# A change to a kernel

A Trainium2 kernel in raw Bass. Each change is traced through the code before it is run; then its result is given, and at the end why.

## The inputs

From the reference program:

~~~python
kernel_name = 'mk_rec_standalone_d1_rec_r8_8636de'
_drawn_inputs = setup_inputs
def setup_inputs(seed: int=0):
    np.random.seed(seed)
    _w = jnp.asarray
    def _rec_inputs():
        import jax
        import jax.numpy as jnp
        _rk = jax.random.key(seed)
        r_bottom_output = -0.000185639 + 0.999941 * jax.random.normal(jax.random.fold_in(_rk, 1), (2048, 27, 128), jnp.float32)
        return r_bottom_output
    r_bottom_output = _rec_inputs()
    def _L0_rec_setup():
        import jax, jax.numpy as jnp
        import numpy as np
        BATCH, NUM_INPUTS, EMB = (4096, 27, 128)
        TOP_SIZES = [1024, 1024, 512, 256, 1]
        INPUT_DIMS = NUM_INPUTS * (NUM_INPUTS - 1) // 2 + EMB + 1
        _TRIL_R, _TRIL_C = np.tril_indices(NUM_INPUTS, k=-1)
        key = jax.random.key(seed)
        ks = jax.random.split(key, 12)
        inp = {'bottom_output': jax.random.normal(ks[0], (BATCH, NUM_INPUTS, EMB), jnp.float32)}
        dims = [INPUT_DIMS] + TOP_SIZES
        for i in range(5):
            fan_in, fan_out = (dims[i], dims[i + 1])
            W = jax.random.normal(ks[1 + 2 * i], (fan_out, fan_in), jnp.float32) * np.sqrt(2.0 / (fan_in + fan_out))
            b = jax.random.normal(ks[2 + 2 * i], (fan_out,), jnp.float32) * np.sqrt(1.0 / fan_out)
            if i == 0:
                W = W.at[:, -1].set(0.0)
            inp[f'W{i}'] = W
            inp[f'b{i}'] = b
        return inp
    _L0_rec_all = _L0_rec_setup()
    _L0_rec_in = {k: v for k, v in _L0_rec_all.items() if k in ('W0', 'b0', 'W1', 'b1', 'W2', 'b2', 'W3', 'b3', 'W4', 'b4')}
    del _L0_rec_all
    return {'r_bottom_output': r_bottom_output, 'L0_rec_W0': _L0_rec_in['W0'], 'L0_rec_b0': _L0_rec_in['b0'], 'L0_rec_W1': _L0_rec_in['W1'], 'L0_rec_b1': _L0_rec_in['b1'], 'L0_rec_W2': _L0_rec_in['W2'], 'L0_rec_b2': _L0_rec_in['b2'], 'L0_rec_W3': _L0_rec_in['W3'], 'L0_rec_b3': _L0_rec_in['b3'], 'L0_rec_W4': _L0_rec_in['W4'], 'L0_rec_b4': _L0_rec_in['b4']}
def setup_inputs(seed=0):
    import zlib
    import numpy as np
    out = dict(_drawn_inputs(seed))
    spreads = {}
    factors = {'L0_rec_b0': 8.0, 'L0_rec_b1': 8.0, 'L0_rec_b2': 4.431}
    for name, (base, spread) in spreads.items():
        noise = np.random.default_rng([zlib.crc32(name.encode()), seed]).standard_normal(out[name].shape)
        drawn = base * np.exp(spread * noise) if base else spread * noise
        out[name] = jnp.asarray(drawn.astype(out[name].dtype))
    for name, factor in factors.items():
        out[name] = (out[name] * factor).astype(out[name].dtype)
    return out
~~~

## The kernel

This version passes the check below. Parts that the changes do not touch are left out, as marked.

~~~python
import numpy as np
import concourse.bass as bass
from concourse import mybir
from contextlib import ExitStack
BATCH, INPUTS, EMB = 2048, 27, 128
SIZES = [1024, 1024, 512, 256]
P = 128
CHUNK = 512
CHUNKS = BATCH // CHUNK
SUB = 128
SUBS = CHUNK // SUB
GROUP = 4
QUAD = P // GROUP
SLICE_GROUPS = 8
HALF_GROUPS = SLICE_GROUPS // 2
SCOLS = SLICE_GROUPS * GROUP * INPUTS
EVEN = INPUTS + INPUTS % 2
GCOLS = GROUP * EVEN
USED = (GROUP - 1) * QUAD + INPUTS
BANK = 512
SLICES_SUB = SUB // (GROUP * SLICE_GROUPS)
SLICES = SUBS * SLICES_SUB
HALVES = 2 * SLICES
SQUARES = ((1, 12), (2, 6), (4, 3))
CORNERS = (8, 3)
ENDS = INPUTS - 25
DIAG = QUAD + 1
PAIR_SLOTS = sum(n * side * side for n, side in SQUARES + (CORNERS,)) + INPUTS * ENDS
PAIR_OPS = len(SQUARES) + 2
PAIR_TILES = 3
PAIRS_TILE = PAIR_SLOTS // PAIR_TILES
assert PAIR_SLOTS == PAIR_TILES * PAIRS_TILE and PAIRS_TILE < P
KT0 = 1 + PAIR_TILES
ZERO_ROW = PAIRS_TILE
XSLOTS = 4
KT1, KT2, KT3 = SIZES[0] // P, SIZES[1] // P, SIZES[2] // P
MT0, MT1, MT2, MT3 = (s // P for s in SIZES)
TILES = MT0 + MT1 + MT2 + MT3
LOAD = 1024
W0_LOADS = KT0
W2_LOADS = KT2 * SIZES[2] // LOAD
assert SIZES[0] == KT1 * P == KT3 * SIZES[3] == LOAD and MT1 % 2 == 0 and SLICES % XSLOTS == 0
def slot_pairs():
    slots = []
    for n, side in SQUARES:
        slots += [(2 * side * b + i, 2 * side * b + side + 1 + j)
                  for b in range(n) for i in range(side) for j in range(side)]
    n, side = CORNERS
    slots += [(side * b + i, side * b + 1 + j) for b in range(n) for i in range(side) for j in range(side)]
    slots += [(i, INPUTS - ENDS + j) for i in range(INPUTS) for j in range(ENDS)]
    return slots
# ... lines 52 to 63 left out
def rec_program(nc, x_t, x0_t, w0, w1, w2, w3, w4, biases, b4, out):
    f32, f32r = mybir.dt.float32, mybir.dt.float32r
    ALU = mybir.AluOpType
    ACT = mybir.ActivationFunctionType
    ctx = ExitStack()
    with ctx:
        def sb(name, shape, dt=f32):
            return ctx.enter_context(nc.sbuf_tensor(name, shape, dt))
        def sem(name):
            return ctx.enter_context(nc.semaphore(name))
        with nc.sbuf_tensor("w0raw", [P, KT0, SIZES[0]], f32) as w0raw, \
                nc.sbuf_tensor("w2raw", [P, KT2 * SIZES[2]], f32) as w2raw, \
                nc.sbuf_tensor("w3raw", [P, KT3 * SIZES[3]], f32) as w3raw:
# ... lines 77 to 82 left out
        w1_parts = nc.dram_tensor("w1_parts", [MT1, P, 2, KT1 * P], f32, kind="Internal").ap()
# ... lines 84 to 88 left out
        ident = sb("ident", [P, P])
        xraw = sb("xraw", [P, XSLOTS, SCOLS])
        with nc.sbuf_tensor("xpad", [P, 2 * XSLOTS, SLICE_GROUPS * GROUP, QUAD], f32) as xpad:
            pass
        xs = sb("xs", [P, XSLOTS, 2, SLICE_GROUPS * GROUP, QUAD], f32r)
        x0raw = sb("x0raw", [P, CHUNK])
        grams2 = sb("grams2", [P, 2, SLICE_GROUPS, 2, INPUTS])
        grams = sb("grams", [P, SUB // GROUP, INPUTS])
        turned = sb("turned", [P, INPUTS, QUAD])
        pairs = sb("pairs", [P, PAIR_TILES * PAIRS_TILE])
        featH, featL = sb("featH", [P, KT0, CHUNK], f32r), sb("featL", [P, KT0, CHUNK], f32r)
        h1h, h1l = sb("h1h", [P, MT0, CHUNK], f32r), sb("h1l", [P, MT0, CHUNK], f32r)
        h2h, h2l = sb("h2h", [P, 2, CHUNK], f32r), sb("h2l", [P, 2, CHUNK], f32r)
        act_out = sb("act_out", [P, 2, CHUNK])
        y = stage[0:1, :, :].rearrange("o a b -> o (a b)")
        H3 = MT0 - MT2
        work = ctx.enter_context(nc.psum_tensor("work", [P, 2, BANK], f32))
        acc = ctx.enter_context(nc.psum_tensor("acc", [P, 4, BANK], f32))
        gps = ctx.enter_context(nc.psum_tensor("gps", [P, 2, BANK], f32))
        small_in = sem("small_in")
        w0_in = [sem(f"w0_in{n}") for n in range(W0_LOADS)]
        w2_in, w3_in = [sem(f"w2_in{n}") for n in range(W2_LOADS)], sem("w3_in")
        w_in = [sem(f"w_in{i}") for i in range(2)]
        x_in = [sem(f"x_in{i}") for i in range(XSLOTS)]
        x0_in = sem("x0_in")
        ident_zero, ident_done, zero_done = sem("ident_zero"), sem("ident_done"), sem("zero_done")
        table_in = sem("table_in")
        xpads_zero, pads_done = sem("xpads_zero"), sem("pads_done")
        w0_hi, w0_done = sem("w0_hi"), sem("w0_done")
        w1_hi, w1_done = sem("w1_hi"), sem("w1_done")
        w2_hi, w2_done = sem("w2_hi"), sem("w2_done")
        w3_hi, w3_done = sem("w3_hi"), sem("w3_done")
        w1_kept = [sem(f"w1_kept{i}") for i in range(2)]
        w1_in = [sem(f"w1_in{i}") for i in range(2)]
        w4_hi, w4_done = sem("w4_hi"), sem("w4_done")
        xpad_done = sem("xpad_done")
        xh_done, xl_done = sem("xh_done"), sem("xl_done")
        gram_done, grams_out, half_sums = sem("gram_done"), sem("grams_out"), sem("half_sums")
        turned_done, pairs_done = sem("turned_done"), sem("pairs_done")
        pairs_t, pairs_hi, pairs_lo = sem("pairs_t"), sem("pairs_hi"), sem("pairs_lo")
        dense_hi, dense_done = sem("dense_hi"), sem("dense_done")
        left_done, left_relu = sem("left_done"), sem("left_relu")
        left_hi, left_split = sem("left_hi"), sem("left_split")
        tile_done, relu_done = sem("tile_done"), sem("relu_done")
        hi_done, split_done = sem("hi_done"), sem("split_done")
        logits_done, y_done, out_done = sem("logits_done"), sem("y_done"), sem("out_done")
        def ge(eng, s, value):
            if not (isinstance(value, int) and value <= 0):
                eng.wait_ge(s, value)
        def at_first(c):
            return isinstance(c, int) and c == 0
        def by_sample(buf, p):
            return buf[:, p % XSLOTS, :].rearrange("p (b n) -> p b n", n=INPUTS)
        def w0_piece(buf, n):
            width = SIZES[0] // W0_LOADS
            return buf[:, :, n * width:(n + 1) * width]
        def w2_part(buf, n):
            return buf[:, n * LOAD:(n + 1) * LOAD]
        def parts(g, p):
            return SLICES * (g - 1) + p + 1
        def kept(m):
            return 16 * (m // 2 + 1)
        def refilled(c, m):
            return 16 * (MT1 // 2 * (c - 1) + m // 2 + 1)
        EARLY = 2
        def nth(c, layer, m, more=True):
            if layer == 0 and m < EARLY:
                return m if at_first(c) else TILES * c + (m - EARLY if m == 0 else m)
            first = {0: 0, 1: MT0, 2: MT0 + MT1, 3: MT0 + MT1 + MT2 + (1 if more else 0)}
            return TILES * c + first[layer] + m
        def slot(layer, m, more=True):
            return nth(0, layer, m, more) % 2 if (layer, m) != (0, 1) else 1
        L0_STEPS = KT0 * (MT0 - EARLY)
        L1_STEPS = KT1 * MT1
        STEPS = L0_STEPS + L1_STEPS + MT2 * KT2
        TURN_BEHIND = 10
        def plan(starts, gap, last):
            half_at, turn_at, step = {}, {}, None
            for h in range(HALVES):
                step = starts[h] if h < len(starts) else step + 3
                sub, behind = divmod(h - 1 - TURN_BEHIND, 2 * SLICES_SUB)
                if behind == 0 and sub >= 0:
                    turn_at[step] = sub
                    step += gap
                half_at[step] = h
            turn_at[last] = SUBS - 1
            assert sorted(turn_at.values()) == list(range(SUBS)) and max(half_at) < last < STEPS
            return half_at, turn_at
        plans = [plan([3, 8, 13, 18, 23], 2, STEPS - 2)] + [plan([1], 3, STEPS - 6)] * (CHUNKS - 2) + [({}, {})]
        def before(c, step):
            half_at, turn_at = plans[c]
            return (sum(x < step for x in half_at), sum(x < step for x in turn_at))
        LEFT, RIGHT = slice(0, CHUNK // 2), slice(CHUNK // 2, CHUNK)
        SMALL_AFTER = 9
        W0_AFTER = [5, 7, 8, 10]
        W0_HI_AFTER = [4, 7, 9, 11]
        W4_AT = 12
        WARM = 15
        TRANSPOSE_AT = SLICES_SUB + 2
        LAST_TURN = 4
        def columns(c):
            return RIGHT if at_first(c) else slice(0, CHUNK)
        AHEAD = XSLOTS - 1
        def loads_at(m):
            return range(2 * m + 2 * XSLOTS + 2, min(2 * m + 2 * XSLOTS + 4, SLICES))
        def pair_bank(first):
            return acc[:, 2, :] if first else gps[:, 0, :]
        def first_banks(p):
            banks = gps[:, :, :], acc[:, 0:2, :], work[:, :, :]
            return banks[p % 3]
        def banks_used(p):
            return p - 3
        def first_grams(s):
            return grams2[:, :, :, :, :].rearrange("p a g t n -> p (a g t) n") if s % 2 else grams[:, :, :]
        block = ctx.enter_context(nc.Block())
        W1_AT = {38: 2, 50: 3, 62: 4, 74: 5, 86: 6, 98: 7}
        W2_AT = {34: 0, 54: 1, 78: 2, 102: 3}
        W3_AT = 106
        assert all(L0_STEPS + KT1 + (KT1 + MT2) * (m - 2) < at < L0_STEPS + KT1 + (KT1 + MT2) * (m - 1) - MT2
                   for at, m in W1_AT.items())
        def interleave(c, on_half, on_turn, on_tile, after_tile, on_step=lambda step: None):
            half_at, turn_at = plans[c]
            step = 0
            def passed(steps):
                nonlocal step
                for step in range(step, step + steps):
                    if step in half_at:
                        on_half(half_at[step])
                    if step in turn_at:
                        on_turn(turn_at[step])
                    on_step(step)
                step += 1
            for m in range(EARLY, MT0):
                passed(KT0)
                on_tile(0, m)
            for m in range(MT1):
                passed(KT1)
                on_tile(1, m)
                if m:
                    passed(MT2)
                after_tile(m)
            passed(MT2)
        @block.sync
        def _(sp):
            def load_x(g, p):
                n = SLICES * g + p
                if isinstance(g, int) and n < SLICES + XSLOTS:
                    ge(sp, xpad_done, n - XSLOTS + 1)
                elif p < XSLOTS:
                    sp.wait_ge(gram_done, 2 * (n - XSLOTS + 1))
                else:
                    sp.wait_ge(xl_done, parts(g, p - XSLOTS))
                sp.dma_start(xraw[:, p % XSLOTS, :], x_t[n, :, :]).then_inc(x_in[p % XSLOTS], 16)
            def load_x0(g):
                ge(sp, dense_done, g)
                sp.dma_start(x0raw[:, :], x0_t[g, :, :]).then_inc(x0_in, 16)
            def load_w1(m):
                if m >= 2:
                    sp.wait_ge(w1_done, m - 1)
                sp.dma_start(stage[:, m % 2, :], w1[m, :, :]).then_inc(w_in[m % 2], 16)
            def keep_w1(m):
                sp.wait_ge(w1_done, m + 1)
                sp.dma_start(w1_parts[m, :, :, :], w1s[:, m % 2, :, :].bitcast(f32)).then_inc(w1_kept[m % 2], 16)
            def refill_w1(c, m):
                sp.wait_ge(w1_kept[m % 2], kept(m))
                sp.wait_ge(tile_done, nth(c, 1, m - 2) + 1 if m >= 2 else nth(c - 1, 1, MT1 - 2 + m) + 1)
                sp.dma_start(w1s[:, m % 2, :, :].bitcast(f32), w1_parts[m, :, :, :]).then_inc(w1_in[m % 2], 16)
            for p in range(SLICES):
                load_x(0, p)
                if p == SMALL_AFTER:
                    sp.dma_start(bias[:, :], biases).then_inc(small_in, 16)
                    sp.dma_start(w4raw[:, :, :], w4).then_inc(small_in, 16)
                    sp.dma_start(bias4[:, :], b4.to_broadcast([P, 1])).then_inc(small_in, 16)
                if p in W0_AFTER:
                    n = W0_AFTER.index(p)
                    sp.dma_start(w0_piece(w0raw, n), w0_piece(w0.rearrange("k p m -> p k m"), n)).then_inc(w0_in[n], 16)
                if p == W0_AFTER[0] + 1:
                    load_x0(0)
            for p in range(2):
                load_x(1, p)
            for m in range(2):
                load_w1(m)
            for p in range(2, XSLOTS):
                load_x(1, p)
            for n in range(W2_LOADS):
                sp.dma_start(w2_part(w2raw, n), w2[n, :, :]).then_inc(w2_in[n], 16)
            sp.dma_start(w3raw[:, :], w3).then_inc(w3_in, 16)
            load_x0(1)
            def body(c):
                more, later = c + 1 < CHUNKS, c + 2 < CHUNKS
                for m in range(2 if c else 0):
                    refill_w1(c, m)
                if c == 0:
                    x_before_keep = {0: (4, 5), 1: (6, 7, 8), 2: (9, 10), 3: (11, 12), 4: (13, 14), 5: (15,)}
                elif more:
                    for p in range(XSLOTS, 2 * XSLOTS + 2):
                        load_x(c + 1, p)
                for m in range(MT1):
                    if c == 0:
                        for p in x_before_keep.get(m, ()):
                            load_x(c + 1, p)
                        keep_w1(m)
                        if m + 2 < MT1:
                            load_w1(m + 2)
                    else:
                        if m + 2 < MT1:
                            refill_w1(c, m + 2)
                        for p in loads_at(m) if more else []:
                            load_x(c + 1, p)
                    if later and m == 3:
                        load_x0(c + 2)
                if later:
                    for p in range(XSLOTS):
                        load_x(c + 2, p)
            for c in range(CHUNKS):
                body(c)
            sp.wait_ge(y_done, CHUNKS)
            sp.dma_start(out.rearrange("(o p) t -> o (p t)", o=1), y[:, :]).then_inc(out_done, 16)
            sp.wait_ge(out_done, 16)
        @block.gpsimd
        def _(pool):
            pool.memset(ident[:, :], 0.0).then_inc(ident_zero, 1)
            pool.wait_ge(ident_zero, 1)
            pool.affine_select(out=ident[:, :], in_=ident[:, :], compare_op=ALU.not_equal, fill=1.0, base=0,
                               pattern=[[-1, P]], channel_multiplier=1).then_inc(ident_done, 1)
        @block.scalar
        def _(act):
            def grams_from_psum(g, h):
                n = HALVES * g + h
                act.wait_ge(gram_done, n + 1)
                if h % 2 == 0 and h >= 4:
                    act.wait_ge(half_sums, SLICES * (g - 1) + h // 2 - 1)
                at = h % 2 * HALF_GROUPS
                for q in range(GROUP):
                    rows = slice(q * QUAD, min((q + 1) * QUAD, USED))
                    src = gps[rows].rearrange("p b (g w) -> p (b g) w", w=2 * P)[:, :, 0:2 * GCOLS]
                    src = src.rearrange("p g (t c) -> p g t c", c=GCOLS)
                    last = act.activation(grams2[rows, h // 2 % 2, at:at + HALF_GROUPS, :, :],
                                          src[:, :, :, q * EVEN:q * EVEN + INPUTS], ACT.Copy)
                last.then_inc(grams_out, 1)
            def first_from_psum(p):
                act.wait_ge(gram_done, 2 * (p + 1))
# ... lines 331 to 334 left out
                for q in range(GROUP):
# ... lines 336 to 339 left out
                    last = act.activation(dst, src[:, :, :, q * INPUTS:(q + 1) * INPUTS], ACT.Copy)
                last.then_inc(grams_out, 2)
            def pairs_hi_part(g, s, first=False):
                act.wait_ge(pairs_t, SUBS * g + s + 1)
                dst = featH[0:PAIRS_TILE, 1:KT0, s * SUB:(s + 1) * SUB]
                src = pair_bank(first)[0:PAIRS_TILE, 0:PAIR_TILES * SUB].rearrange("p (t b) -> p t b", b=SUB)
                act.activation(dst, src, ACT.Copy).then_inc(pairs_hi, 1)
            def relu(c, layer, m, bank, more=True):
                n, row = nth(c, layer, m, more), [0, MT0, MT0 + MT1, MT0 + MT1 + MT2][layer] + m
                act.wait_ge(tile_done, n + 1)
                ge(act, split_done, n - 1)
                cols = columns(c) if layer == 0 else slice(0, CHUNK)
                act.activation(act_out[:, slot(layer, m, more), cols], bank[:, cols], ACT.Relu,
                               bias=bias[:, row:row + 1]).then_inc(relu_done, 1)
            def relu_left(m):
                act.wait_ge(left_done, m + 1)
                ge(act, left_split, m - 1)
                act.activation(act_out[:, m % 2, LEFT], work[:, m % 2, LEFT], ACT.Relu, bias=bias[:, m:m + 1])\
                   .then_inc(left_relu, 1)
            def w0_hi_part(n):
                act.wait_ge(w0_in[n], 16)
                act.activation(w0_piece(w0h, n), w0_piece(w0raw, n), ACT.Copy).then_inc(w0_hi, 1)
            def w2_hi_part(n):
                act.wait_ge(w2_in[n], 16)
                act.activation(w2_part(w2h, n), w2_part(w2raw, n), ACT.Copy).then_inc(w2_hi, 1)
            def w3_hi_part():
                act.wait_ge(w3_in, 16)
                act.activation(w3h[:, :], w3raw[:, :], ACT.Copy).then_inc(w3_hi, 1)
            def w1_hi_part(m):
                act.wait_ge(w_in[m % 2], kept(m))
                if m >= 2:
                    act.wait_ge(tile_done, nth(0, 1, m - 2) + 1)
                    act.wait_ge(w1_kept[m % 2], kept(m - 2))
                act.activation(w1s[:, m % 2, 0, :], stage[:, m % 2, :], ACT.Copy).then_inc(w1_hi, 1)
# ... lines 374 to 377 left out
            for p in range(SLICES):
                first_from_psum(p)
                if p >= TRANSPOSE_AT and (p - TRANSPOSE_AT) % SLICES_SUB == 0:
                    pairs_hi_part(0, (p - TRANSPOSE_AT) // SLICES_SUB, True)
                if p in W0_HI_AFTER:
                    w0_hi_part(W0_HI_AFTER.index(p))
                if p == W4_AT:
                    act.wait_ge(small_in, 48)
                    act.activation(w4s[:, :, 0:1], w4raw[:, :, :], ACT.Copy).then_inc(w4_hi, 1)
            for m in range(MT0):
                if m == LAST_TURN:
                    pairs_hi_part(0, SUBS - 1, True)
                relu_left(m)
                if m in (3, 5):
                    w1_hi_part(m // 2 - 1)
            def body(c, more):
                def on_half(h):
                    if more:
                        grams_from_psum(c + 1, h)
                def on_turn(s):
                    if more:
                        pairs_hi_part(c + 1, s)
                def on_tile(layer, m):
                    relu(c, layer, m, work[:, m % 2, :])
                def after_tile(m):
                    pass
                def on_step(step):
                    if c == 0 and step in W1_AT:
                        w1_hi_part(W1_AT[step])
                    if c == 0 and step in W2_AT:
                        w2_hi_part(W2_AT[step])
                    if c == 0 and step == W3_AT:
                        w3_hi_part()
                interleave(c, on_half, on_turn, on_tile, after_tile, on_step)
                for m in range(MT2):
                    relu(c, 2, m, acc[:, m, :])
                if more:
                    relu(c + 1, 0, 0, work[:, 0, :])
                for m in range(MT3):
                    relu(c, 3, m, acc[:, m, :], more)
                if more:
                    relu(c + 1, 0, 1, work[:, 1, :])
            for m in range(EARLY):
                relu(0, 0, m, work[:, m, :])
            for c in range(CHUNKS):
                body(c, c + 1 < CHUNKS)
        @block.vector
        def _(dve):
            for i in range(XSLOTS):
                dve.memset(xpad[:, 2 * i:2 * i + 2, :, INPUTS:], 0.0).then_inc(xpads_zero, 1)
            def input_parts(g, p):
                n = SLICES * g + p
                hi, lo = xs[:, p % XSLOTS, 0, :, 0:INPUTS], xs[:, p % XSLOTS, 1, :, 0:INPUTS]
                dve.wait_ge(x_in[p % XSLOTS], 16 * (SLICES // XSLOTS * g + p // XSLOTS + 1))
                ge(dve, gram_done, 2 * (n - XSLOTS + 1))
                dve.tensor_copy(hi, by_sample(xraw, p)).then_inc(xh_done, 1)
                dve.wait_ge(xh_done, parts(g, p))
                dve.tensor_tensor(lo, by_sample(xraw, p), hi.bitcast(f32), ALU.subtract).then_inc(xl_done, 1)
            def dense_parts(g):
                dve.wait_ge(x0_in, 16 * (g + 1))
                dve.tensor_copy(featH[:, 0, :], x0raw[:, :]).then_inc(dense_hi, 1)
                dve.wait_ge(dense_hi, g + 1)
                dve.tensor_tensor(featL[:, 0, :], x0raw[:, :], featH[:, 0, :].bitcast(f32), ALU.subtract)\
                   .then_inc(dense_done, 1)
            def half_sum(g, p):
                n = SLICES * g + p
                dve.wait_ge(grams_out, 2 * (n + 1))
                ge(dve, turned_done, SUBS * g + p // SLICES_SUB)
                at = p % SLICES_SUB * SLICE_GROUPS
                dve.scalar_tensor_tensor(out=grams[0:USED, at:at + SLICE_GROUPS, :],
                                         in0=grams2[0:USED, p % 2, :, 0, :], scalar=0.5,
                                         in1=grams2[0:USED, p % 2, :, 1, :], op0=ALU.mult, op1=ALU.add)\
                   .then_inc(half_sums, 1)
            def rectangles():
                v = turned[:, 0, 0:1]
                def both(at, col, blocks, apart, rows, cols):
                    size = blocks * rows * cols
                    dst = pairs[:, at:at + size].rearrange("p (b i j) -> p b i j", i=rows, j=cols)
                    direct = bass.AP(v.tensor, v.offset + col,
                                     [v.ap[0], (apart * DIAG, blocks), (QUAD, rows), (1, cols)])
                    across = bass.AP(v.tensor, v.offset + col * QUAD,
                                     [v.ap[0], (apart * DIAG, blocks), (1, rows), (QUAD, cols)])
                    return dst, direct, across
# ... lines 461 to 467 left out
                yield both(at, INPUTS - ENDS, 1, 0, INPUTS, ENDS)
            def first_pairs(s):
                dve.wait_ge(grams_out, 2 * SLICES_SUB * (s + 1))
                ge(dve, pairs_done, PAIR_OPS * s)
                dve.transpose(turned[:, :, :], first_grams(s).rearrange("p g m -> p m g")).then_inc(turned_done, 1)
                dve.wait_ge(turned_done, s + 1)
                ge(dve, pairs_t, s)
                for dst, one, _ in rectangles():
                    dve.tensor_copy(dst, one).then_inc(pairs_done, 1)
            def pair_products(g, s):
                n = SUBS * g + s
                dve.wait_ge(half_sums, SLICES_SUB * (n + 1 - SUBS))
                dve.wait_ge(pairs_done, PAIR_OPS * n)
                dve.transpose(turned[:, :, :], grams[:, :, :].rearrange("p g m -> p m g")).then_inc(turned_done, 1)
                dve.wait_ge(turned_done, n + 1)
                dve.wait_ge(pairs_t, n)
                for dst, one, other in rectangles():
                    dve.tensor_tensor(dst, one, other, ALU.add).then_inc(pairs_done, 1)
            def half_point(g, h):
                p = h // 2
                if h % 2 == 0:
                    ahead = AHEAD if g > 1 else AHEAD - 1
                    if p + ahead < SLICES:
                        input_parts(g, p + ahead)
                else:
                    half_sum(g, p)
                    if p % SLICES_SUB == SLICES_SUB - 1:
                        pair_products(g, p // SLICES_SUB)
            def pairs_lo_part(g, s, first=False):
                dve.wait_ge(pairs_hi, SUBS * g + s + 1)
                at = slice(s * SUB, (s + 1) * SUB)
                src = pair_bank(first)[0:PAIRS_TILE, 0:PAIR_TILES * SUB].rearrange("p (t b) -> p t b", b=SUB)
                dve.tensor_tensor(featL[0:PAIRS_TILE, 1:KT0, at], src, featH[0:PAIRS_TILE, 1:KT0, at].bitcast(f32),
                                  ALU.subtract).then_inc(pairs_lo, 1)
            def split(c, layer, m, hi, lo, more=True):
                n, cols = nth(c, layer, m, more), columns(c) if layer == 0 else slice(0, CHUNK)
                full, hi, lo = act_out[:, slot(layer, m, more), cols], hi[:, cols], lo[:, cols]
                dve.wait_ge(relu_done, n + 1)
                dve.tensor_copy(hi, full).then_inc(hi_done, 1)
                dve.wait_ge(hi_done, n + 1)
                dve.tensor_tensor(lo, full, hi.bitcast(f32), ALU.subtract).then_inc(split_done, 1)
            def answers(c):
                dve.wait_ge(logits_done, c + 1)
                dst = y[:, :].rearrange("o (p t) -> o t p", t=CHUNKS * SUBS)[:, c * SUBS:(c + 1) * SUBS, :]
                dve.tensor_scalar(dst, acc[0:1, 3, :].rearrange("o (s p) -> o s p", p=SUB), bias4[0:1, 0:1], None,
                                  ALU.add).then_inc(y_done, 1)
            def split_left(m):
                full, hi, lo = act_out[:, m % 2, LEFT], h1h[:, m, LEFT], h1l[:, m, LEFT]
                dve.wait_ge(left_relu, m + 1)
                dve.tensor_copy(hi, full).then_inc(left_hi, 1)
                dve.wait_ge(left_hi, m + 1)
                dve.tensor_tensor(lo, full, hi.bitcast(f32), ALU.subtract).then_inc(left_split, 1)
            def w0_lo_part(n):
                dve.wait_ge(w0_hi, n + 1)
                dve.tensor_tensor(w0_piece(w0l, n), w0_piece(w0raw, n), w0_piece(w0h, n).bitcast(f32),
                                  ALU.subtract).then_inc(w0_done, 1)
            def w1_lo_part(m):
                dve.wait_ge(w1_hi, m + 1)
                dve.tensor_tensor(w1s[:, m % 2, 1, :], stage[:, m % 2, :], w1s[:, m % 2, 0, :].bitcast(f32),
                                  ALU.subtract).then_inc(w1_done, 1)
            def w2_lo_part(n):
                dve.wait_ge(w2_hi, n + 1)
                dve.tensor_tensor(w2_part(w2l, n), w2_part(w2raw, n), w2_part(w2h, n).bitcast(f32), ALU.subtract)\
                   .then_inc(w2_done, 1)
            def w3_lo_part():
                dve.wait_ge(w3_hi, 1)
                dve.tensor_tensor(w3l[:, :], w3raw[:, :], w3h[:, :].bitcast(f32), ALU.subtract).then_inc(w3_done, 1)
            def zero_pads(i):
                dve.wait_ge(gram_done, 2 * (SLICES - 2 * (XSLOTS - 1 - i)))
                dve.memset(xs[:, i, :, :, INPUTS:].bitcast(f32), 0.0).then_inc(pads_done, 1)
            def pad_input(p):
                dve.wait_ge(x_in[p % XSLOTS], 16 * (p // XSLOTS + 1))
                ge(dve, gram_done, 2 * (p - 2 * XSLOTS + 1))
                dve.tensor_copy(xpad[:, p % (2 * XSLOTS), :, 0:INPUTS], by_sample(xraw, p)).then_inc(xpad_done, 1)
            dve.memset(featH[:, KT0 - 1, :].bitcast(f32), 0.0).then_inc(zero_done, 1)
            dve.memset(featL[:, KT0 - 1, :].bitcast(f32), 0.0).then_inc(zero_done, 1)
            dve.wait_ge(zero_done, 2)
            dve.wait_ge(xpads_zero, XSLOTS)
            for p in range(8):
                pad_input(p)
            first_pairs(0)
            for p in range(8, 10):
                pad_input(p)
            w0_lo_part(0)
            pad_input(10)
            pairs_lo_part(0, 0, True)
            pad_input(11)
            first_pairs(1)
            pad_input(12)
            dense_parts(0)
            w0_lo_part(1)
            pad_input(13)
            pairs_lo_part(0, 1, True)
            pad_input(14)
            w0_lo_part(2)
            pad_input(15)
            first_pairs(2)
            w0_lo_part(3)
            dve.wait_ge(w4_hi, 1)
            dve.tensor_tensor(w4s[:, :, 1:2], w4raw[:, :, :], w4s[:, :, 0:1].bitcast(f32), ALU.subtract)\
               .then_inc(w4_done, 1)
            zero_pads(0)
            input_parts(1, 0)
            pairs_lo_part(0, 2, True)
            first_pairs(3)
            split_left(0)
            split_left(1)
            zero_pads(1)
            input_parts(1, 1)
            split_left(2)
            split_left(3)
            pairs_lo_part(0, 3, True)
            split_left(4)
            split_left(5)
            w1_lo_part(0)
            split_left(6)
            split_left(7)
            for i in range(2, XSLOTS):
                zero_pads(i)
            def body(c, more):
                def on_half(h):
                    if more:
                        half_point(c + 1, h)
                def on_turn(s):
                    if more:
                        pairs_lo_part(c + 1, s)
                def on_tile(layer, m):
                    if layer == 0:
                        split(c, 0, m, h1h[:, m, :], h1l[:, m, :])
                        if c and m == EARLY + 1:
                            answers(c - 1)
                        if c == 0 and m == MT0 - 1:
                            w1_lo_part(1)
                    else:
                        split(c, 1, m, h2h[:, m % 2, :], h2l[:, m % 2, :])
                def after_tile(m):
                    if more and m == 2:
                        dense_parts(c + 1)
                def on_step(step):
                    if c == 0 and step in W1_AT:
                        w1_lo_part(W1_AT[step])
                    if c == 0 and step in W2_AT:
                        w2_lo_part(W2_AT[step])
                    if c == 0 and step == W3_AT:
                        w3_lo_part()
                interleave(c, on_half, on_turn, on_tile, after_tile, on_step)
                for m in range(MT2):
                    split(c, 2, m, h1h[:, H3 + m, :], h1l[:, H3 + m, :])
                if more:
                    split(c + 1, 0, 0, h1h[:, 0, :], h1l[:, 0, :])
                later = c + 2 < CHUNKS
                if later:
                    input_parts(c + 2, 0)
                for m in range(MT3):
                    split(c, 3, m, h2h[:, m, :], h2l[:, m, :], more)
                if later:
                    input_parts(c + 2, 1)
                if more:
                    split(c + 1, 0, 1, h1h[:, 1, :], h1l[:, 1, :])
                if later:
                    input_parts(c + 2, 2)
                if not more:
                    answers(c)
# ... lines 631 to 635 left out
        def _(pe):
            def product(dst, wh, wl, ah, al, start, stop):
                pe.matmul(dst, wl, ah, start=start, stop=False)
                pe.matmul(dst, wh, ah, start=False, stop=False)
                return pe.matmul(dst, wh, al, start=False, stop=stop)
            def first_gram(p):
                pe.wait_ge(xpad_done, p + 1)
                ge(pe, grams_out, 2 * (banks_used(p) + 1))
                for k in range(SLICE_GROUPS):
                    four = xpad[:, p % (2 * XSLOTS), k * GROUP:(k + 1) * GROUP, :]
                    at = k % HALF_GROUPS * GROUP * INPUTS
                    last = pe.matmul(first_banks(p)[:, k // HALF_GROUPS, at:at + GROUP * INPUTS],
                                     four.rearrange("p b n -> p (b n)"), four[:, :, 0:INPUTS], start=True, stop=True)
                last.then_inc(gram_done, 2)
            def gram_half(g, h, turned_before):
                n, p = HALVES * g + h, h // 2
                pe.wait_ge(xl_done, parts(g, p))
                pe.wait_ge(grams_out, n)
                pe.wait_ge(pairs_lo, SUBS * g + turned_before)
                for j in range(HALF_GROUPS):
                    k = h % 2 * HALF_GROUPS + j
                    four = slice(k * GROUP, (k + 1) * GROUP)
                    last = pe.matmul(gps[0:USED, j // 2, j % 2 * 2 * P:j % 2 * 2 * P + 2 * GCOLS],
                                     xs[:, p % XSLOTS, 0, four, :].rearrange("p b n -> p (b n)")[:, 0:USED],
                                     xs[:, p % XSLOTS, :, four, 0:EVEN], start=True, stop=True)
                last.then_inc(gram_done, 1)
            def transpose_pairs(g, s, halves_before, first=False):
                pe.wait_ge(pairs_done, PAIR_OPS * (SUBS * g + s + 1))
                if first:
                    ge(pe, pairs_lo, s)
                else:
                    pe.wait_ge(grams_out, HALVES * g + halves_before)
                for t in range(PAIR_TILES):
                    last = pe.transpose(pair_bank(first)[0:PAIRS_TILE, t * SUB:(t + 1) * SUB],
                                        pairs[:, t * PAIRS_TILE:(t + 1) * PAIRS_TILE], ident[:, :])
                last.then_inc(pairs_t, 1)
            def layer0_products(m, samples, after_step=lambda: None):
                cols = slice(m * P, (m + 1) * P)
                for k in range(KT0):
                    rows = slice(0, P if k == 0 else PAIRS_TILE if k < KT0 - 1 else ZERO_ROW + 1)
                    last = product(work[:, m % 2, samples], w0h[rows, k, cols], w0l[rows, k, cols],
                                   featH[rows, k, samples], featL[rows, k, samples], k == 0, k == KT0 - 1)
                    if k < KT0 - 1:
                        after_step()
                return last
            def layer0_left(m):
                if m == 0:
                    pe.wait_ge(grams_out, 2 * (SLICES - 1))
                    pe.wait_ge(dense_done, 1)
                    pe.wait_ge(pairs_lo, SUBS // 2)
                if m % (MT0 // W0_LOADS) == 0:
                    pe.wait_ge(w0_done, m // (MT0 // W0_LOADS) + 1)
                ge(pe, left_relu, m - 1)
                layer0_products(m, LEFT).then_inc(left_done, 1)
            def layer0(c, m, after_step=lambda: None):
                if m == 0:
                    pe.wait_ge(dense_done, c + 1)
                    pe.wait_ge(pairs_lo, SUBS * (c + 1))
                if at_first(c) and m < EARLY:
                    pe.wait_ge(left_relu, MT0 - 1 + m)
                if m >= EARLY:
                    pe.wait_ge(relu_done, nth(c, 0, m) - 1)
                layer0_products(m, columns(c), after_step).then_inc(tile_done, 1)
            def layer1(c, m, k):
# ... lines 700 to 712 left out
                if k == KT1 - 1:
                    last.then_inc(tile_done, 1)
            def layer2(c, k, after_step):
                pe.wait_ge(split_done, nth(c, 1, k) + 1)
                if c == 0 and k % 2 == 0:
                    pe.wait_ge(w2_done, k // 2 + 1)
                for m in range(MT2):
# ... lines 720 to 722 left out
                    if k == KT2 - 1:
                        last.then_inc(tile_done, 1)
                    after_step()
            def layer3(c, m):
                for k in range(KT3):
                    if m == 0:
                        pe.wait_ge(split_done, nth(c, 2, k) + 1)
                    cols = slice(k * SIZES[3] + m * P, k * SIZES[3] + (m + 1) * P)
                    last = product(acc[:, m, :], w3h[:, cols], w3l[:, cols], h1h[:, H3 + k, :], h1l[:, H3 + k, :],
                                   k == 0, k == KT3 - 1)
                last.then_inc(tile_done, 1)
            def layer4(c, more):
                pe.wait_ge(w4_done, 1)
                for k in range(MT3):
                    n, whole = nth(c, 3, k, more), acc[0:1, 3, :]
                    pe.wait_ge(hi_done, n + 1)
                    pe.matmul(whole, w4s[:, k, 1:2], h2h[:, k, :], start=k == 0, stop=False)
                    pe.matmul(whole, w4s[:, k, 0:1], h2h[:, k, :], start=False, stop=False)
                    pe.wait_ge(split_done, n + 1)
                    last = pe.matmul(whole, w4s[:, k, 0:1], h2l[:, k, :], start=False, stop=k == MT3 - 1)
                last.then_inc(logits_done, 1)
            pe.wait_ge(ident_done, 1)
            for _ in range(WARM):
                pe.transpose(acc[:, 3, 0:P], ident[:, :], ident[:, :])
            for p in range(SLICES):
                first_gram(p)
                if p >= TRANSPOSE_AT and (p - TRANSPOSE_AT) % SLICES_SUB == 0:
                    transpose_pairs(0, (p - TRANSPOSE_AT) // SLICES_SUB, 0, True)
            for m in range(MT0):
                if m == LAST_TURN:
                    transpose_pairs(0, SUBS - 1, 0, True)
                layer0_left(m)
            for m in range(EARLY):
                layer0(0, m)
            def body(c, more):
                half_at, turn_at = plans[c]
                step = 0
                def after_step():
                    nonlocal step
                    if more and step in half_at:
                        gram_half(c + 1, half_at[step], before(c, step)[1])
                    if more and step in turn_at:
                        transpose_pairs(c + 1, turn_at[step], before(c, step)[0])
                    step += 1
                if c == 0:
                    pe.wait_ge(pads_done, XSLOTS)
                for m in range(EARLY, MT0):
                    layer0(c, m, after_step)
                    after_step()
                    if c and m == EARLY:
                        layer4(c - 1, True)
                for m in range(MT1):
                    for k in range(KT1):
                        layer1(c, m, k)
                        after_step()
                    if m:
                        layer2(c, m - 1, after_step)
                layer2(c, KT2 - 1, after_step)
                if more:
                    layer0(c + 1, 0)
                if c == 0:
                    pe.wait_ge(w3_done, 1)
                for m in range(MT3):
                    layer3(c, m)
                if more:
                    layer0(c + 1, 1)
                else:
                    layer4(c, False)
            for c in range(CHUNKS):
                body(c, c + 1 < CHUNKS)
def kernel(**inputs):
# ... lines 794 to 796 left out
    W = [np.ascontiguousarray(inputs[f"L0_rec_W{i}"]) for i in range(5)]
    b = [np.ascontiguousarray(inputs[f"L0_rec_b{i}"]) for i in range(5)]
    xs = x.reshape(GROUP, QUAD, CHUNKS * SUBS, INPUTS, EMB)
    x_t = xs.transpose(2, 1, 0, 3, 4).reshape(CHUNKS * SLICES, SLICE_GROUPS * GROUP * INPUTS, EMB).transpose(0, 2, 1)
# ... lines 801 to 811 left out
    def given(name, a):
        arrays[name] = np.ascontiguousarray(a)
        return nc.dram_tensor(name, arrays[name].shape, mybir.dt.from_np(a.dtype), kind="ExternalInput").ap()
    args = [given("x_t", x_t), given("x0_t", x0_t), given("w0_t", w0), given("w1_t", w1), given("w2_t", w2),
            given("w3_t", w3), given("w4_t", w4), given("biases", biases), given("b4", b[4].reshape(1, 1))]
    out = nc.dram_tensor("out_0", (BATCH, 1), mybir.dt.float32, kind="ExternalOutput").ap()
# ... lines 818 to 821 left out
~~~

## The check

Each version is built for the chip and then run in the instruction-level simulator with its race detector on. The run must end, and the outputs must be finite and agree with the reference within bounds. A version can fail by a data race, a semaphore race, a deadlock, NaN or inf, wrong values, a read of memory that it has not written, or a refusal by the build. The simulator fills memory that was never written with NaN and refuses most reads of bytes that still belong to an earlier tile.

## Change 1, to the kernel above

~~~diff
--- before.py
+++ after.py
@@ -33,6 +33,7 @@
 KT0 = 1 + PAIR_TILES
 ZERO_ROW = PAIRS_TILE
 XSLOTS = 4
+FIRST_SLOTS = 2 * XSLOTS
 KT1, KT2, KT3 = SIZES[0] // P, SIZES[1] // P, SIZES[2] // P
 MT0, MT1, MT2, MT3 = (s // P for s in SIZES)
 TILES = MT0 + MT1 + MT2 + MT3
@@ -97,6 +98,8 @@
         turned = sb("turned", [P, INPUTS, QUAD])
         pairs = sb("pairs", [P, PAIR_TILES * PAIRS_TILE])
         featH, featL = sb("featH", [P, KT0, CHUNK], f32r), sb("featL", [P, KT0, CHUNK], f32r)
+        with nc.sbuf_tensor("xfirst", [P, FIRST_SLOTS, SCOLS], f32) as xfirst:
+            pass
         h1h, h1l = sb("h1h", [P, MT0, CHUNK], f32r), sb("h1l", [P, MT0, CHUNK], f32r)
         h2h, h2l = sb("h2h", [P, 2, CHUNK], f32r), sb("h2l", [P, 2, CHUNK], f32r)
         act_out = sb("act_out", [P, 2, CHUNK])
@@ -110,6 +113,7 @@
         w2_in, w3_in = [sem(f"w2_in{n}") for n in range(W2_LOADS)], sem("w3_in")
         w_in = [sem(f"w_in{i}") for i in range(2)]
         x_in = [sem(f"x_in{i}") for i in range(XSLOTS)]
+        x_first = [sem(f"x_first{i}") for i in range(XSLOTS + FIRST_SLOTS)]
         x0_in = sem("x0_in")
         ident_zero, ident_done, zero_done = sem("ident_zero"), sem("ident_done"), sem("zero_done")
         table_in = sem("table_in")
@@ -139,6 +143,12 @@
             return isinstance(c, int) and c == 0
         def by_sample(buf, p):
             return buf[:, p % XSLOTS, :].rearrange("p (b n) -> p b n", n=INPUTS)
+        def first_slot(p):
+            if XSLOTS <= p < XSLOTS + FIRST_SLOTS:
+                return xfirst[:, p - XSLOTS, :]
+            return xraw[:, p % XSLOTS, :]
+        def loads_of_slot(g, p):
+            return SLICES // XSLOTS * (g - 1) + 1 + p // XSLOTS + 1
         def w0_piece(buf, n):
             width = SIZES[0] // W0_LOADS
             return buf[:, :, n * width:(n + 1) * width]
@@ -161,12 +171,11 @@
         L0_STEPS = KT0 * (MT0 - EARLY)
         L1_STEPS = KT1 * MT1
         STEPS = L0_STEPS + L1_STEPS + MT2 * KT2
-        TURN_BEHIND = 10
-        def plan(starts, gap, last):
+        def plan(first, starts, turn_behind, gap, last):
             half_at, turn_at, step = {}, {}, None
-            for h in range(HALVES):
-                step = starts[h] if h < len(starts) else step + 3
-                sub, behind = divmod(h - 1 - TURN_BEHIND, 2 * SLICES_SUB)
+            for h in range(first, HALVES):
+                step = starts[h - first] if h - first < len(starts) else step + 3
+                sub, behind = divmod(h - 1 - turn_behind, 2 * SLICES_SUB)
                 if behind == 0 and sub >= 0:
                     turn_at[step] = sub
                     step += gap
@@ -174,14 +183,14 @@
             turn_at[last] = SUBS - 1
             assert sorted(turn_at.values()) == list(range(SUBS)) and max(half_at) < last < STEPS
             return half_at, turn_at
-        plans = [plan([3, 8, 13, 18, 23], 2, STEPS - 2)] + [plan([1], 3, STEPS - 6)] * (CHUNKS - 2) + [({}, {})]
+        plans = [plan(1, [2, 7, 12, 17, 22], 11, 2, STEPS - 4)] + [plan(0, [1], 10, 3, STEPS - 6)] * (CHUNKS - 2) + [({}, {})]
         def before(c, step):
             half_at, turn_at = plans[c]
-            return (sum(x < step for x in half_at), sum(x < step for x in turn_at))
+            return HALVES - len(half_at) + sum(x < step for x in half_at), sum(x < step for x in turn_at)
         LEFT, RIGHT = slice(0, CHUNK // 2), slice(CHUNK // 2, CHUNK)
         SMALL_AFTER = 9
-        W0_AFTER = [5, 7, 8, 10]
-        W0_HI_AFTER = [4, 7, 9, 11]
+        W0_AFTER = [9, 11, 12, 14]
+        W0_HI_AFTER = [8, 10, 12, 14]
         W4_AT = 12
         WARM = 15
         TRANSPOSE_AT = SLICES_SUB + 2
@@ -201,9 +210,9 @@
         def first_grams(s):
             return grams2[:, :, :, :, :].rearrange("p a g t n -> p (a g t) n") if s % 2 else grams[:, :, :]
         block = ctx.enter_context(nc.Block())
-        W1_AT = {38: 2, 50: 3, 62: 4, 74: 5, 86: 6, 98: 7}
-        W2_AT = {34: 0, 54: 1, 78: 2, 102: 3}
-        W3_AT = 106
+        W1_AT = {36: 2, 47: 3, 62: 4, 72: 5, 86: 6, 98: 7}
+        W2_AT = {33: 0, 58: 1, 77: 2, 103: 3}
+        DENSE_AT, W3_AT = 112, 114
         assert all(L0_STEPS + KT1 + (KT1 + MT2) * (m - 2) < at < L0_STEPS + KT1 + (KT1 + MT2) * (m - 1) - MT2
                    for at, m in W1_AT.items())
         def interleave(c, on_half, on_turn, on_tile, after_tile, on_step=lambda step: None):
@@ -232,8 +241,13 @@
         def _(sp):
             def load_x(g, p):
                 n = SLICES * g + p
-                if isinstance(g, int) and n < SLICES + XSLOTS:
-                    ge(sp, xpad_done, n - XSLOTS + 1)
+                if n < XSLOTS + FIRST_SLOTS:
+                    sp.dma_start(first_slot(p), x_t[n, :, :]).then_inc(x_first[p], 16)
+                    return
+                if n < SLICES:
+                    sp.wait_ge(xpad_done, n - XSLOTS - FIRST_SLOTS + 1)
+                elif n < SLICES + XSLOTS:
+                    sp.wait_ge(xpad_done, n - XSLOTS + 1)
                 elif p < XSLOTS:
                     sp.wait_ge(gram_done, 2 * (n - XSLOTS + 1))
                 else:
@@ -262,7 +276,7 @@
                 if p in W0_AFTER:
                     n = W0_AFTER.index(p)
                     sp.dma_start(w0_piece(w0raw, n), w0_piece(w0.rearrange("k p m -> p k m"), n)).then_inc(w0_in[n], 16)
-                if p == W0_AFTER[0] + 1:
+                if p == W0_AFTER[0] - 1:
                     load_x0(0)
             for p in range(2):
                 load_x(1, p)
@@ -295,7 +309,7 @@
                             refill_w1(c, m + 2)
                         for p in loads_at(m) if more else []:
                             load_x(c + 1, p)
-                    if later and m == 3:
+                    if later and m == (3 if c else MT1 - 1):
                         load_x0(c + 2)
                 if later:
                     for p in range(XSLOTS):
@@ -390,6 +404,7 @@
                 relu_left(m)
                 if m in (3, 5):
                     w1_hi_part(m // 2 - 1)
+            grams_from_psum(1, 0)
             def body(c, more):
                 def on_half(h):
                     if more:
@@ -428,7 +443,7 @@
             def input_parts(g, p):
                 n = SLICES * g + p
                 hi, lo = xs[:, p % XSLOTS, 0, :, 0:INPUTS], xs[:, p % XSLOTS, 1, :, 0:INPUTS]
-                dve.wait_ge(x_in[p % XSLOTS], 16 * (SLICES // XSLOTS * g + p // XSLOTS + 1))
+                dve.wait_ge(x_in[p % XSLOTS], 16 * loads_of_slot(g, p))
                 ge(dve, gram_done, 2 * (n - XSLOTS + 1))
                 dve.tensor_copy(hi, by_sample(xraw, p)).then_inc(xh_done, 1)
                 dve.wait_ge(xh_done, parts(g, p))
@@ -536,53 +551,52 @@
                 dve.wait_ge(gram_done, 2 * (SLICES - 2 * (XSLOTS - 1 - i)))
                 dve.memset(xs[:, i, :, :, INPUTS:].bitcast(f32), 0.0).then_inc(pads_done, 1)
             def pad_input(p):
-                dve.wait_ge(x_in[p % XSLOTS], 16 * (p // XSLOTS + 1))
+                dve.wait_ge(x_first[p] if p < XSLOTS + FIRST_SLOTS else x_in[p % XSLOTS], 16)
                 ge(dve, gram_done, 2 * (p - 2 * XSLOTS + 1))
-                dve.tensor_copy(xpad[:, p % (2 * XSLOTS), :, 0:INPUTS], by_sample(xraw, p)).then_inc(xpad_done, 1)
+                dve.tensor_copy(xpad[:, p % (2 * XSLOTS), :, 0:INPUTS], first_slot(p).rearrange("p (b n) -> p b n", n=INPUTS)).then_inc(xpad_done, 1)
             dve.memset(featH[:, KT0 - 1, :].bitcast(f32), 0.0).then_inc(zero_done, 1)
             dve.memset(featL[:, KT0 - 1, :].bitcast(f32), 0.0).then_inc(zero_done, 1)
             dve.wait_ge(zero_done, 2)
             dve.wait_ge(xpads_zero, XSLOTS)
-            for p in range(8):
+            for p in range(9):
                 pad_input(p)
             first_pairs(0)
-            for p in range(8, 10):
-                pad_input(p)
-            w0_lo_part(0)
+            pad_input(9)
             pad_input(10)
             pairs_lo_part(0, 0, True)
             pad_input(11)
             first_pairs(1)
             pad_input(12)
-            dense_parts(0)
-            w0_lo_part(1)
             pad_input(13)
+            w0_lo_part(0)
             pairs_lo_part(0, 1, True)
             pad_input(14)
+            w0_lo_part(1)
+            first_pairs(2)
+            pad_input(15)
+            dense_parts(0)
             w0_lo_part(2)
-            pad_input(15)
-            first_pairs(2)
+            pairs_lo_part(0, 2, True)
+            zero_pads(0)
             w0_lo_part(3)
             dve.wait_ge(w4_hi, 1)
             dve.tensor_tensor(w4s[:, :, 1:2], w4raw[:, :, :], w4s[:, :, 0:1].bitcast(f32), ALU.subtract)\
                .then_inc(w4_done, 1)
-            zero_pads(0)
+            split_left(0)
+            first_pairs(3)
+            split_left(1)
             input_parts(1, 0)
-            pairs_lo_part(0, 2, True)
-            first_pairs(3)
-            split_left(0)
-            split_left(1)
-            zero_pads(1)
-            input_parts(1, 1)
             split_left(2)
             split_left(3)
             pairs_lo_part(0, 3, True)
             split_left(4)
+            input_parts(1, 1)
             split_left(5)
             w1_lo_part(0)
             split_left(6)
             split_left(7)
-            for i in range(2, XSLOTS):
+            half_point(1, 0)
+            for i in range(1, XSLOTS):
                 zero_pads(i)
             def body(c, more):
                 def on_half(h):
@@ -601,13 +615,15 @@
                     else:
                         split(c, 1, m, h2h[:, m % 2, :], h2l[:, m % 2, :])
                 def after_tile(m):
-                    if more and m == 2:
+                    if more and c and m == 2:
                         dense_parts(c + 1)
                 def on_step(step):
                     if c == 0 and step in W1_AT:
                         w1_lo_part(W1_AT[step])
                     if c == 0 and step in W2_AT:
                         w2_lo_part(W2_AT[step])
+                    if c == 0 and step == DENSE_AT:
+                        dense_parts(1)
                     if c == 0 and step == W3_AT:
                         w3_lo_part()
                 interleave(c, on_half, on_turn, on_tile, after_tile, on_step)
@@ -651,7 +667,8 @@
                 n, p = HALVES * g + h, h // 2
                 pe.wait_ge(xl_done, parts(g, p))
                 pe.wait_ge(grams_out, n)
-                pe.wait_ge(pairs_lo, SUBS * g + turned_before)
+                if g > 1 or turned_before:
+                    pe.wait_ge(pairs_lo, SUBS * g + turned_before)
                 for j in range(HALF_GROUPS):
                     k = h % 2 * HALF_GROUPS + j
                     four = slice(k * GROUP, (k + 1) * GROUP)
@@ -752,6 +769,8 @@
                 if m == LAST_TURN:
                     transpose_pairs(0, SUBS - 1, 0, True)
                 layer0_left(m)
+            pe.wait_ge(pads_done, 1)
+            gram_half(1, 0, 0)
             for m in range(EARLY):
                 layer0(0, m)
             def body(c, more):
~~~

### Trace

1. The diff, hunk by hunk.
   - `FIRST_SLOTS` = 8.
   - `xfirst` [P, 8, 864] f32 is opened and closed before `h1h`, `h1l`.
   - `x_first` adds twelve semaphores.
   - `first_slot` and `loads_of_slot` are new.
   - `plan` takes `first` and `turn_behind`. `plans[0]` starts at half 1, and `before` adds the missing halves.
   - `W0_AFTER`, `W0_HI_AFTER`, `W1_AT`, `W2_AT` and `W3_AT` move; `DENSE_AT` is new.
   - Sync: `load_x` has new branches, and two of the three `load_x0` calls move.
   - Scalar: `grams_from_psum(1, 0)` runs before the bodies.
   - Vector: `input_parts` counts, `pad_input` source, prologue order, `half_point(1, 0)`, and `dense_parts(1)` at a step.
   - PE: `gram_half` drops a `pairs_lo` wait for g = 1 with nothing turned. `gram_half(1, 0)` runs early behind `pads_done` 1.

2. Bytes of `xfirst`. It holds 8·864·4 = 27648 bytes per partition. `h1h` and `h1l` behind it take 16384 each, 32768 together, so the footprint does not grow and `xfirst` stays inside them. Does a `split_left` overwrite an unread x slice? The last reader is `pad_input(11)`. `split_left(0)` waits for `left_relu` 1, which needs `left_done` 1, which needs `grams_out` 30, so first grams 0 to 14 and `xpad_done` 15 have happened. The DMA writes were awaited through `x_first[p]`. Every reader is ordered before the overwrite.

3. Loads and counts. Slices 0..3 go to `xraw` and 4..11 to `xfirst`, with no wait. n = 12 rewrites `xraw` slot 0 after `xpad_done` 1, and n = 15 rewrites slot 3 after 4. n = 16 waits for 13 and n = 19 for 16, the latest readers of those slots. `x_in[0]` reaches 16 by n = 12 and 32 by n = 16. `loads_of_slot(1, 0)` = 2; (1, 4) gives 3; (2, 0) gives 6 = 1 + 4 + 1. The second load on a semaphore is issued only after `pad_input` consumed the first, so no two DMAs fill one count.

4. Can the vector prologue deadlock?
   - `pad_input(8)` needs gram 0.
   - `first_pairs(0)` needs `grams_out` 8.
   - `pairs_lo_part(0, 0)` needs gram 6.
   - `first_pairs(1)` needs grams to 7.
   - `w0_lo_part(0)` needs ACT past slice 8, with `xpad_done` at 14 by then. Its load is issued at p = 9, where Sync has met no wait.
   - `pairs_lo_part(0, 1)` needs gram 10.
   - `first_pairs(2)` needs `grams_out` 24.
   - `w0_lo_part(2)` needs slice 12, and `pairs_lo_part(0, 2)` needs slice 14 with `pairs_done` 15.
   - `split_left(0)` needs `dense_done` 1, `pairs_lo` 2 and `w0_done` 1.

   All are earlier in the respective queues. `first_pairs(3)` precedes `split_left(1)`, so PE at m = 4 finds `pairs_done` 20. The last `w0_lo_part` precedes all splits. The reuse waits of `first_from_psum` are left out; the transposes that free `grams` and `grams2` still precede the DVE operations that need slices 8 and 12.

5. The early `gram_half(1, 0)`. It writes `gps` banks 0 and 1, last used by first gram 15; `grams_out` 32 covers that evacuation. It reads `xs` slot 0, data and pad. `xl_done` 1 covers the data, and `pads_done` 1 is `zero_pads(0)`, the first increment in DVE order. Slot 0 overlays `xpad` slots 0 and 1, last read by grams 8 and 9; `zero_pads(0)` waits for `gram_done` 20, exactly those.

6. Does dropping `pairs_lo` 4 expose something? For chunk 0 the transposes use `acc[:, 2, :]`, not `gps`. ACT then writes `grams2` half 0 with no `half_sums` wait, while `first_pairs(3)` transposes from all of `grams2`. PE passed `transpose_pairs(0, 3)` at m = 4, behind `pairs_done` 20, before this gram. ACT waits for `gram_done` 33, so the transpose out of `grams2` has completed. `half_sum(1, 0)` also keeps `turned_done` 4 for `grams`.

7. Inputs ahead of pads. `input_parts(1, 1)` and (1, 2) now write `xs` columns 0:27 before `zero_pads(1)` and (2) write 27:. The ranges are disjoint. Their `gram_done` waits are 28 and 30, where slots 1 and 2 need grams to 11 and to 13, that is 24 and 28. PE waits for `pads_done` 4 before other slots are read.

8. Plan 0: h = 1..5 at 2, 7, 12, 17, 22; h = 6 at 25; h = 11 at 40. Turn 0 is at 43 with h = 12 at 45, turn 1 at 69 with h = 20 at 71, turn 2 at 95 with h = 28 at 97, h = 31 at 106, turn 3 at 116. STEPS = 24 + 64 + 32 = 120, so `assert` holds. `before(0, 43)` = 1 + 11 = 12, and the transpose into `gps` bank 0 waits for `grams_out` 44, halves 0..11 evacuated. The gram at 45 waits for `pairs_lo` 5. `before(0, 116)` gives 32. Pair products fall at 28, 54, 80 and 106; each later one finds its previous turn at 43, 69 or 95.

9. Weight steps. The W1 windows are 32<36<40, 44<47<52, 56<62<64, 68<72<76, 80<86<88, 92<98<100. Layer 2 consumes w2 parts at steps 40, 64, 88 and 112; they come at 33, 58, 77 and 103. `W3_AT` 114 is under 120, and PE waits for `w3_done` only after the loop.
   Sync: slice 6 needs `xl_done` 3 from `half_point(1, 0)`, 8 needs 5 at step 17, 12 needs 9 at 45, and 15 needs 12 at 63, behind `keep_w1(4)` at 62. Slice 15 is used at h = 26, step 89. No queue loops back.

10. Dense. `dense_parts(1)` at 112 rewrites `featH[:, 0, :]` and `featL` long after the last layer-0 `tile_done` reached DVE through `relu_done`. Does Sync block on it? `load_x0(2)` waits for `dense_done` 2 at m = 7, and that DVE operation needs only `x0_in` 32, issued before the bodies. `load_x0(3)` waits for 3, made in body 1.

11. The raw weight buffers. Their overlays are in left-out lines. If `w1s` lies over `w0raw`, `w1_hi_part(0)` follows `relu_left(3)`, which needs `left_split` 2, after all four `w0_lo_part`. `stage` is loaded behind `xpad_done` 14, now after no `w0_lo_part` at all. Before the change it was already loaded with parts 2 and 3 pending. The `w0_piece` cuts run through every k row, so an overlay of `stage` on `w0raw` across whole rows would have clashed before. This is evidence rather than a closing line for a partial column overlap, the remaining unseen point.

12. Weighing. No printed access is unordered, every traced count agrees, and space does not grow. The riskiest new access is ACT writing `grams2` for half 0, closed by PE's `pe.wait_ge(pairs_done, PAIR_OPS * (SUBS * g + s + 1))` ahead of `gram_done` 33. The forecast is that the version should pass, with the hidden weight-buffer layout as residual doubt.

Verdict before the run: it passes the check (chance of passing: 88 in 100).

### Result

The version passed the check.

## Why change 1 passed

A near version deadlocked:

~~~text
DeadlockException: Deadlock detected!
simulate(): machine quiescent with 17 timeline(s) still parked — deadlock:
  Core 0: SP waits for DVE, DVE waits for SP.
  Core 0: SP is stuck at I-132 (DMACopy, kernel.py:258): dense_done (Sem161) is 1 and must be >= 2. DVE I-1688 (TensorTensor, kernel.py:455) would add 1, but comes 47 instructions after I-1614, where DVE is stuck; 2 more instructions would add to it.
  Core 0: DVE is stuck at I-1614 (EventSemaphore, just before kernel.py:448): x_in1 (Sem113) is 64 and must be >= 80. SP I-134 (DMACopy, kernel.py:255) would add 16, but comes 1 instruction after I-132, where SP is stuck; 8 more instructions would add to it.
[cut]
~~~

From that version to this one:

~~~diff
--- before.py
+++ after.py
@@ -310,5 +310,5 @@
                         for p in loads_at(m) if more else []:
                             load_x(c + 1, p)
-                    if later and m == 3:
+                    if later and m == (3 if c else MT1 - 1):
                         load_x0(c + 2)
                 if later:
~~~

The place most easily broken is Sync's order of loads in body 0. The change moves `dense_parts(1)` to `DENSE_AT` = 112, and `load_x0(2)` must wait for its increment through `ge(sp, dense_done, g)`, that is for `dense_done` 2. Every instruction behind that wait is held as well.

The near version issued `load_x0(2)` at m = 3. The loads of slices 13, 14 and 15 of chunk 1 come at m = 4 and m = 5. The Vector engine needs slice 13 at h = 22, step 77, through `input_parts(1, 13)`, whose wait is 16·(2 + 13 // 4) = 80 on `x_in[1]`. The message shows exactly this: `x_in1` is 64 and must be 80, its DMA sits behind I-132, and I-132 waits for `dense_done` 2, which DVE would add only 47 instructions later.

The passing version has `m == (3 if c else MT1 - 1)`. At m = 7 all slices of chunk 1 are issued, and `keep_w1(7)` needs only the step-98 weight part. The loads of chunk 2 behind it are first used after the interleaved steps, so step 112 is reached. In the original kernel `dense_parts(1)` ran after tile m = 2, that is after step 55, and its plan needed slice 13 only at step 81, which made m = 3 safe there. The deciding rule is the one the message shows: a queue blocked on a wait issues nothing behind it.

On a chip. No chip run of this version is shown, and a pass in the simulator leaves that open.

The trace in hindsight. The forecast was right. Step 10 decided it: it asked whether Sync blocks on `dense_done`, placed `load_x0(2)` at m = 7 and found that the Vector operation needs only `x0_in` 32. Together with step 9, which showed slice 15, the last of chunk 1, issued behind `keep_w1(4)`, this rules out the cycle, though neither step said that m = 3 would hang. Step 11 rested on left-out lines and a guess about where the raw weight buffers lie; the pass settles that no clash shows in the simulator. Step 4 left the waits of `first_from_psum` unseen, and the run ended without a deadlock there.

To carry over. When a producer is moved later in one engine's order, find every queue that waits for its count and check that nothing the producer's engine needs earlier is issued behind that wait.
